# A change to a kernel

A Trainium2 kernel in Tile. Each change is traced through the code before it is run; then its result is given, and at the end why.

## The inputs

From the reference program:

~~~python
kernel_name = 'mk_conv_preact_d2_conv_nchw64_07db83'
~~~

The reference program's inputs, by name, type and shape:

~~~text
x: float32 [4, 64, 256, 256]
L0_conv_w_in: float32 [510, 64]
L0_conv_w_dw: float32 [170, 1, 3, 3]
L0_conv_fft_weight: float32 [170, 1, 1, 8, 5]
L0_conv_w_out: float32 [64, 170]
L1_conv_ln1_g: float32 [2, 64]
L1_conv_ln1_b: float32 [2, 64]
L1_conv_lam_re: float32 [2, 64]
L1_conv_lam_im: float32 [2, 64]
L1_conv_B_re: float32 [2, 64, 64]
L1_conv_B_im: float32 [2, 64, 64]
L1_conv_C_re: float32 [2, 64, 128]
L1_conv_C_im: float32 [2, 64, 128]
L1_conv_D: float32 [2, 64]
L1_conv_log_step: float32 [2, 64]
L1_conv_ln2_g: float32 [2, 64]
L1_conv_ln2_b: float32 [2, 64]
L1_conv_ff_enc: float32 [2, 64, 64]
L1_conv_ff_dec: float32 [2, 64, 64]
L1_conv_fusion_w: float32 [64, 128]
L1_conv_fusion_b: float32 [64]
~~~

## The kernel

This version passes the check below. Parts that the changes do not touch are left out, as marked.

~~~python
import math
from contextlib import ExitStack
import numpy as np
import concourse.bass as bass
import concourse.tile as tile
from concourse import mybir
from concourse._compat import with_exitstack
F32 = mybir.dt.float32
I32 = mybir.dt.int32
AF = mybir.ActivationFunctionType
ALU = mybir.AluOpType
PSUM = bass.MemoryType.PSUM
DRAM = bass.MemoryType.DRAM
C = 64
HID = 170
S = 256
P = 128
GROUPS = (64, 64, 42)
LN_EPS = 1e-5
GN_EPS = 1e-5
R0 = 8
NS0 = S // R0
R1 = 16
NS1 = S // R1
NCH = S * S // 16
SEG = 512
NSEG = NCH // SEG
def _layout(parts):
    at, n = {}, 0
    for name, width in parts:
        at[name] = (n, width)
        n += width
    return at, n
CONST_AT, CONST_N = _layout(
    [("ident", 128), ("swap", 128), ("nswap", 128), ("cen", 128), ("gm", 128), ("q2t", 128),
     ("qi2", 128), ("selt", 128), ("on2", 2), ("sgn", 1)]
)
W0_AT, W0_N = _layout([("gw", 384), ("ow", 384), ("wfr", 340), ("fwt", 170)])
PRM = ("lre", "lim", "lst", "d", "g1", "b1", "g2", "b2")
W1_AT, W1_N = _layout(
    [("bst", 64), ("bsw", 64), ("cf1", 64), ("cf2", 64), ("cb1", 64), ("cb2", 64),
     ("enc", 128), ("dec", 64), ("ft", 64)] + [(n, 1) for n in PRM] + [("fb", 1)]
)
def _constants():
    out = np.zeros((P, CONST_N), np.float64)
    def put(name, a):
        o, w = CONST_AT[name]
        out[: a.shape[0], o : o + w] = a
    eye = np.eye(P)
    swap = np.roll(eye, C, axis=0)
    put("ident", eye)
    put("swap", swap)
    put("nswap", -swap)
    put("cen", eye - np.kron(np.eye(2), np.full((C, C), 1.0 / C)))
    pair = np.kron(np.eye(C // 2), np.ones((2, 2)))
    put("gm", np.kron(np.ones((2, 2)), pair) / 4.0)
    put("on2", np.kron(np.eye(2), np.full((C, 1), 1.0 / C)))
    put("sgn", np.concatenate([-np.ones((C, 1)), np.ones((C, 1))]))
    r, c = np.meshgrid(np.arange(8), np.arange(8), indexing="ij")
    q, sel = [], []
    for k1 in range(8):
        for k2 in range(5):
            own = k1 in (0, 4) and k2 in (0, 4)
            if k2 in (0, 4) and k1 > 4:
                continue
            w = np.zeros(40)
            w[k1 * 5 + k2] += 0.5
            w[((8 - k1) % 8 if k2 in (0, 4) else k1) * 5 + k2] += 0.5
            ang = 2 * np.pi * (k1 * r + k2 * c) / 8
            q.append(np.cos(ang).ravel() / 8 * (1 if own else math.sqrt(2)))
            sel.append(w)
            if not own:
                q.append(np.sin(ang).ravel() / 8 * math.sqrt(2))
                sel.append(w)
    q, sel = np.array(q), np.array(sel)
    assert q.shape == (64, 64) and np.allclose(q @ q.T, np.eye(64))
    q = q.reshape(64, 8, 8)
    q2t = np.zeros((8, 2, 8, 2, 64))
    for pc in range(2):
        q2t[:, pc, :, pc, :] = q.transpose(1, 2, 0)
    q2t = q2t.reshape(128, 128)
    put("q2t", q2t)
    qi2 = q2t.reshape(4, 2, 16, 128).transpose(3, 1, 0, 2)
    put("qi2", qi2.reshape(128, 128))
    put("selt", np.concatenate([sel, sel]).T)
    return out.astype(np.float32)
@with_exitstack
def tile_kernel(ctx: ExitStack, tc: tile.TileContext, x, cst, w0, winp, wdwp, w1, out):
    nc = tc.nc
    nb = x.shape[0]
    def new(pool, shape, tag, bufs=None, dt=F32):
        return pool.tile(shape, dt, tag=tag, name=tag, **({} if bufs is None else {"bufs": bufs}))
    cpool = ctx.enter_context(tc.tile_pool(name="const", bufs=1))
    dpool = ctx.enter_context(tc.tile_pool(name="scratch", bufs=1, space=DRAM))
    gpool = ctx.enter_context(tc.tile_pool(name="gn", bufs=2))
    ct = new(cpool, [P, CONST_N], "ct")
    nc.sync.dma_start(out=ct, in_=cst)
    def con(name):
        o, w = CONST_AT[name]
        return ct[:, o : o + w]
    ident, swap, nswap = con("ident"), con("swap"), con("nswap")
    mhalf = new(cpool, [P, 32], "mhalf")
    nc.vector.memset(mhalf, -0.5)
    x1d = [new(dpool, [C, S, S], f"x1d{b}") for b in range(nb)]
    moments2 = [new(cpool, [P, 2], f"mv2_{b}") for b in range(nb)]
    def group_norm(mv, psum, tag, keep):
        ps = new(psum, [P, 512], tag)
        nc.tensor.matmul(ps[:, 0:1], lhsT=con("gm"), rhs=mv[:, 0:1], start=True, stop=True)
        nm = new(gpool, [P, 1], f"nm{keep}")
        nc.vector.tensor_scalar(nm, ps[:, 0:1], -1.0, None, ALU.mult)
        dev = new(gpool, [P, 1], "dev")
        nc.vector.tensor_tensor(dev, mv[:, 0:1], nm, ALU.add)
        var = new(gpool, [P, 1], "var")
        nc.vector.scalar_tensor_tensor(var, dev, dev, mv[:, 1:2], ALU.mult, ALU.add)
        ps2 = new(psum, [P, 512], tag)
        nc.tensor.matmul(ps2[:, 0:1], lhsT=con("gm"), rhs=var, start=True, stop=True)
        ve = new(gpool, [P, 1], "ve")
        nc.vector.tensor_scalar(ve, ps2[:, 0:1], GN_EPS, None, ALU.add)
        rs = new(gpool, [P, 1], f"rs{keep}")
        nc.gpsimd.tensor_tensor(rs, ve, mhalf[:, 0:1], ALU.pow)
        return nm, rs
    def normalise(o, i, nm, rs):
        nc.gpsimd.tensor_scalar(o, i, nm, rs, ALU.add, ALU.mult)
    with ExitStack() as l0:
        wp = l0.enter_context(tc.tile_pool(name="w0", bufs=1))
        ld = l0.enter_context(tc.tile_pool(name="ld0", bufs=2))
        wk = l0.enter_context(tc.tile_pool(name="wk0", bufs=2))
        pp = l0.enter_context(tc.tile_pool(name="ps0", bufs=2, space=PSUM))
        w0t = new(wp, [P, W0_N], "w0t")
        nc.sync.dma_start(out=w0t, in_=w0)
        def wt0(name):
            o, w = W0_AT[name]
            return w0t[:, o : o + w]
        gw = wt0("gw").rearrange("p (g m) -> p g m", g=3)
        ow = wt0("ow").rearrange("p (g m) -> p g m", g=3)
        sw = new(wp, [P, 18, P], "sw")
        with tc.tile_pool(name="prep0", bufs=1) as prep:
            dw = new(prep, [P, 18 * P], "dw")
            nc.sync.dma_start(out=sw.rearrange("p a b -> p (a b)"), in_=winp)
            nc.sync.dma_start(out=dw, in_=wdwp)
            nc.vector.tensor_tensor(sw.rearrange("p a b -> p (a b)"), sw.rearrange("p a b -> p (a b)"), dw, ALU.mult)
        wsp = new(wp, [P, 2, HID], "wsp")
        ps = new(pp, [P, 512], "f1", 1)
        nc.tensor.matmul(ps[:, :HID], lhsT=con("selt")[0:40, :], rhs=wt0("fwt")[0:40, :], start=True, stop=True)
        for k in range(2):
            nc.vector.tensor_copy(wsp[:, k, :], ps[:, :HID])
        def stat_chunk(b, s, stats):
            t = new(ld, [P, 4 * S], "sx", 3)
            for h in range(2):
                nc.sync.dma_start(
                    out=t[h * C : (h + 1) * C, :].rearrange("p (r w) -> p r w", r=4),
                    in_=x[b, :, h * 128 + s * 4 : h * 128 + s * 4 + 4, :],
                )
            for h in range(2):
                nc.vector.bn_stats(stats[:, 2 * s + h, :], t[:, h * 512 : (h + 1) * 512])
        out_stats = {}
        def load(b, s, nm, rs):
            if s == 0:
                out_stats[b] = new(wk, [P, 2 * NS0, 6], "stats2")
            r0 = s * R0
            er = new(ld, [P, 4, S], "er")
            pr = new(ld, [P, R0, 128], "pr")
            at = new(ld, [P, 5, S + 2], "at")
            for k in range(2):
                h = slice(k * C, (k + 1) * C)
                nc.sync.dma_start(out=pr[h], in_=x[b, :, r0 : r0 + R0, k * 128 : (k + 1) * 128])
            for k in range(2):
                h = slice(k * C, (k + 1) * C)
                lo = 1 if (s == 0 and k == 0) else 0
                hi = 4 if (s == NS0 - 1 and k == 1) else 5
                f = r0 - 1 + k + 2 * lo
                nc.sync.dma_start(out=at[h, lo:hi, 1 : S + 1], in_=x[b, :, f : f + 2 * (hi - lo) - 1 : 2, :])
                nc.sync.dma_start(out=er[h], in_=x[b, :, r0 + k : r0 + R0 : 2, :])
            pn = new(wk, [P, 8, R0, 16], "pn")
            normalise(pn, pr.rearrange("p r (j c) -> p j r c", c=16), nm, rs)
            nc.gpsimd.memset(at[:, :, 0 : S + 2 : S + 1], 0.0)
            lo, hi = (1 if s == 0 else 0), (4 if s == NS0 - 1 else 5)
            normalise(at[:, lo:hi, 1 : S + 1], at[:, lo:hi, 1 : S + 1], nm, rs)
            if s == 0:
                nc.gpsimd.memset(at[0:C, 0, 1 : S + 1], 0.0)
                normalise(at[C:P, 0, 1 : S + 1], at[C:P, 0, 1 : S + 1], nm[C:P], rs[C:P])
            if s == NS0 - 1:
                nc.gpsimd.memset(at[C:P, 4, 1 : S + 1], 0.0)
                normalise(at[0:C, 4, 1 : S + 1], at[0:C, 4, 1 : S + 1], nm[0:C], rs[0:C])
            en = new(wk, [P, 4, S], "en")
            normalise(en, er, nm, rs)
            hw = new(wk, [P, 8, 2, HID], "hw")
            return {"er": er, "at": at, "pn": pn, "en": en, "hw": hw, "b": b, "s": s, "stats2": out_stats[b]}
        def spec1(t, j):
            ps = new(pp, [P, 512], "f1", 1)
            nc.tensor.matmul(ps[:, : 2 * HID], lhsT=t["pn"][:, j].rearrange("p r c -> p (r c)"), rhs=wt0("wfr"), start=True, stop=True)
            hs = new(wk, [P, 2 * HID], "hs", 3)
            nc.scalar.copy(hs, ps[:, : 2 * HID])
            t["hs", j] = hs
        def spec2(t, j):
            ps = new(pp, [P, 512], "f2", 1)
            nc.tensor.matmul(ps[:, : 2 * HID], lhsT=con("q2t"), rhs=t.pop(("hs", j)), start=True, stop=True)
            nc.vector.tensor_tensor(
                t["hw"][:, j], ps[:, : 2 * HID].rearrange("p (k c) -> p k c", k=2), wsp, ALU.mult
            )
        def spectral(t):
            for j in range(8):
                spec1(t, j)
                if j:
                    spec2(t, j - 1)
                yield
            spec2(t, 7)
            yield
        def conv(t, half, g):
            c0 = half * 128
            ps = new(pp, [P, 4, 128], "sp")
            def tap(side, dx, first=False, last=False):
                nc.tensor.matmul(
                    ps, lhsT=sw[:, (g * 2 + side) * 3 + dx, :],
                    rhs=t["at"][:, side : side + 4, c0 + dx : c0 + dx + 128], start=first, stop=last,
                )
            tap(0, 0, first=True)
            n = GROUPS[g]
            for j in range(8):
                for o in range(2):
                    nc.tensor.matmul(
                        ps[o * C : o * C + n, :, j * 16 : (j + 1) * 16],
                        lhsT=t["hw"][:, j, half, g * C : g * C + n],
                        rhs=con("qi2")[:, o * C : (o + 1) * C].rearrange("p (m c) -> p m c", m=4),
                        start=False, stop=False,
                    )
            for side, dx in ((0, 1), (0, 2), (1, 0), (1, 1)):
                tap(side, dx)
            tap(1, 2, last=True)
            pg = new(pp, [P, 4, 128], "gate")
            nc.tensor.matmul(pg, lhsT=gw[:, g, :], rhs=t["en"][:, :, c0 : c0 + 128], start=True, stop=True)
            ge = new(wk, [P, 4, 128], "ge")
            nc.scalar.activation(ge, pg, AF.Gelu)
            fu = new(wk, [P, 4, 128], "fu")
            nc.vector.tensor_tensor(fu, ps, ge, ALU.mult)
            t["fu", half, g] = fu
        def project(t, half, g):
            if g == 0:
                t["po"] = new(pp, [P, 4, 128], "po")
            po = t["po"]
            nc.tensor.matmul(po, lhsT=ow[:, g, :], rhs=t.pop(("fu", half, g)), start=(g == 0), stop=(g == 2))
            if g < 2:
                return
            if half == 0:
                t["x1"] = new(wk, [P, 4, S], "x1")
            c0 = half * 128
            o = t["x1"][:, :, c0 : c0 + 128]
            nc.vector.tensor_tensor(o, po, t["er"][:, :, c0 : c0 + 128], ALU.add)
            nc.vector.bn_stats(t["stats2"][:, 2 * t["s"] + half, :], o)
            if half == 1:
                if t["s"] == NS0 - 1:
                    moments(moments2[t["b"]], t["stats2"])
                r0 = t["s"] * R0
                for k in range(2):
                    nc.sync.dma_start(
                        out=x1d[t["b"]][:, r0 + k : r0 + R0 : 2, :], in_=t["x1"][k * C : (k + 1) * C]
                    )
        def moments(mv, stats):
            nc.vector.bn_aggr(mv, stats.rearrange("p a b -> p (a b)"))
            return mv
        stats1 = new(wk, [P, 2 * NS0, 6], "stats1")
        for s in range(NS0):
            stat_chunk(0, s, stats1)
        norm = group_norm(moments(new(gpool, [P, 2], "mv"), stats1), pp, "gate", "1")
        cur = load(0, 0, *norm)
        for _ in spectral(cur):
            pass
        lag = None
        nxt_stats = None
        for b in range(nb):
            for s in range(NS0):
                if b + 1 < nb:
                    if s == 0:
                        nxt_stats = new(wk, [P, 2 * NS0, 6], "stats1")
                    stat_chunk(b + 1, s, nxt_stats)
                if s + 1 < NS0:
                    nxt = load(b, s + 1, *norm)
                elif b + 1 < nb:
                    norm = group_norm(moments(new(gpool, [P, 2], "mv"), nxt_stats), pp, "gate", "1")
                    nxt = load(b + 1, 0, *norm)
                else:
                    nxt = None
                steps = spectral(nxt) if nxt is not None else iter(())
                for half in range(2):
                    for g in range(3):
                        conv(cur, half, g)
                        if lag is not None:
                            project(*lag)
                        lag = (cur, half, g)
                        for _ in range(1 if g else 2):
                            next(steps, None)
                for _ in steps:
                    pass
                cur = nxt
        project(*lag)
    NA, NB = (16, 8), (33, 25)
    wda = [new(dpool, [P, NA[d] * P], f"wda{d}") for d in range(2)]
    wdb = [new(dpool, [P, NB[d] * P], f"wdb{d}") for d in range(2)]
    fxd = [new(dpool, [NS1, 2, P, 8 * S], f"fxd{b}") for b in range(nb)]
    prm = [new(cpool, [P, 9], f"prm{d}") for d in range(2)]
    decay = [new(cpool, [P, 1], f"decay{d}") for d in range(2)]
# ... lines 302 to 306 left out
    TS, TT, STT = nc.vector.tensor_scalar, nc.vector.tensor_tensor, nc.vector.scalar_tensor_tensor
    MAGIC = 12582912.0
    def par(d, name):
        k = (PRM + ("fb",)).index(name)
        return prm[d][:, k : k + 1]
    with ExitStack() as l1w:
        sp = l1w.enter_context(tc.tile_pool(name="prep1", bufs=1))
        pp = l1w.enter_context(tc.tile_pool(name="psw", bufs=4, space=PSUM))
        n_tmp = [0]
        def tmp(n=1, dt=F32):
            n_tmp[0] += 1
            return new(sp, [P, n], f"tmp{n_tmp[0]}", None, dt)
        def exp(v):
            a, n, r, p = tmp(), tmp(), tmp(), tmp()
# ... lines 321 to 337 left out
        def sincos(v):
# ... lines 339 to 342 left out
            rest = 2 * math.pi - 6.28125
            mid = float(np.float32(round(rest * 2**21) / 2**21))
            STT(r, n, -mid, r, ALU.mult, ALU.add)
            STT(r, n, -(rest - mid), r, ALU.mult, ALU.add)
# ... lines 347 to 353 left out
        def cmul(o_r, o_i, a_r, a_i, b_r, b_i):
            n = a_r.shape[-1]
            u, v = new(sp, [P, 256], "cm_u"), new(sp, [P, 256], "cm_v")
            TS(u[:, :n], a_i, b_i, None, ALU.mult)
            TS(v[:, :n], a_i, b_r, None, ALU.mult)
            STT(o_r, a_r, b_r, u[:, :n], ALU.mult, ALU.subtract)
            STT(o_i, a_r, b_i, v[:, :n], ALU.mult, ALU.add)
        def mul(a, b):
            o = tmp()
            TT(o, a, b, ALU.mult)
            return o
# ... lines 365 to 367 left out
        for d in range(2):
            wt = new(sp, [P, W1_N], "w1t")
            nc.sync.dma_start(out=wt, in_=w1[d])
            def w(name):
                o, n = W1_AT[name]
                return wt[:, o : o + n]
# ... lines 374 to 383 left out
            TT(step[d], mag, mag, ALU.mult)
            pr, pi = new(sp, [P, 17], "pr"), new(sp, [P, 17], "pi")
            nc.vector.memset(pr[:, 0:1], 1.0)
            nc.vector.memset(pi[:, 0:1], 0.0)
            nc.vector.tensor_copy(pr[:, 1:2], lbr)
            nc.vector.tensor_copy(pi[:, 1:2], lbi)
            for n in (1, 2, 4, 8):
                o = slice(n + 1, 2 * n + 1)
                cmul(pr[:, o], pi[:, o], pr[:, 1 : n + 1], pi[:, 1 : n + 1], pr[:, n : n + 1], pi[:, n : n + 1])
            nr, den, di = tmp(), mul(lre, lre), tmp()
            TS(nr, lbr, -1.0, None, ALU.add)
# ... lines 395 to 400 left out
            qr, qi = mul(qr, di), mul(qi, di)
            wr, wi = new(sp, [P, 17], "wr"), new(sp, [P, 17], "wi")
            cmul(wr, wi, pr, pi, qr, qi)
            def cols(tag):
                return new(sp, [P, 8], tag + "r"), new(sp, [P, 8], tag + "i")
            er, ei = new(sp, [P, 9], "pher"), new(sp, [P, 9], "phei")
            nc.vector.memset(er[:, 0:1], 1.0)
            nc.vector.memset(ei[:, 0:1], 0.0)
            cmul(er[:, 1:2], ei[:, 1:2], cs, sn, cs, sn)
            for n in (1, 2, 4):
                o = slice(n + 1, 2 * n + 1)
                cmul(er[:, o], ei[:, o], er[:, 1 : n + 1], ei[:, 1 : n + 1], er[:, n : n + 1], ei[:, n : n + 1])
            (e1r, e1i), (e2r, e2i), (ar, ai), (br, bi) = cols("ea"), cols("eb"), cols("ca"), cols("cb")
            cmul(e1r, e1i, er[:, 0:8], ei[:, 0:8], lbr, lbi)
            cmul(e2r, e2i, e1r, e1i, lbr, lbi)
            eneg = new(sp, [P, 8], "eneg")
            TS(eneg, ei[:, 1:9], -1.0, None, ALU.mult)
            cmul(ar, ai, er[:, 1:9], eneg, qr, qi)
            cmul(br, bi, ar, ai, lbr, lbi)
            (sr, si_), (dr, di_) = cols("su"), cols("di")
            for o, w_, op in ((sr, wr, ALU.add), (si_, wi, ALU.add), (dr, wr, ALU.subtract), (di_, wi, ALU.subtract)):
                TT(o, w_[:, 15:7:-1], w_[:, 0:8], op)
                TS(o, o, 0.5, None, ALU.mult)
# ... lines 424 to 433 left out
            ur, ui = r, i
            turns = new(sp, [P, 2, SEG], "turns")
            co, si = turns[:, 0], turns[:, 1]
            nc.vector.memset(co[:, 0:1], 1.0)
            nc.vector.memset(si[:, 0:1], 0.0)
            n = 1
            while n < SEG:
# ... lines 441 to 444 left out
                n *= 2
            TS(si, si, con("sgn"), None, ALU.mult)
            nc.sync.dma_start(out=turnd[d], in_=turns)
            su = tmp()
            TT(su, ui, con("sgn"), ALU.mult)
            TS(rot[d], ident, ur, None, ALU.mult)
            STT(rot[d], nswap, su, rot[d], ALU.mult, ALU.add)
            bsw = new(sp, [P, C], "bsw")
            TS(bsw, w("bsw"), con("sgn"), None, ALU.mult)
            u = new(sp, [P, C], "gu")
            def gmat(o, r, i):
                TS(u, w("bst"), r, None, ALU.mult)
                STT(o, bsw, i, u, ALU.mult, ALU.add)
            gx, gl = new(sp, [P, 7, C], "gx"), new(sp, [P, 7, C], "gl")
            gs, gd = new(sp, [P, 8, C], "gs"), new(sp, [P, 8, C], "gd")
            gb = new(sp, [P, 2, C], "gb")
            for j in range(7):
                gmat(gx[:, j], ar[:, j : j + 1], ai[:, j : j + 1])
# ... lines 463 to 466 left out
            for j in range(2):
                gmat(gb[:, j], wr[:, j : j + 1], wi[:, j : j + 1])
            wta = new(sp, [P, 16, P], "wta")
            wtb = new(sp, [P, 33, P], "wtb")
            def turned(o, *halves):
                ps = new(pp, [P, 512], "pw")
                for h, m in enumerate(halves):
                    nc.tensor.matmul(ps[h * C : (h + 1) * C, :P], lhsT=m, rhs=ident, start=True, stop=True)
                nc.vector.tensor_copy(o, ps[:, :P])
            for k, g in enumerate((gs, gd)):
                if d == 1:
                    for r in range(4):
                        turned(wta[:, k * 4 + r], g[:, 2 * r], g[:, 2 * r + 1])
                else:
                    for q in range(8):
                        turned(wta[:, k * 8 + q], g[:, q], g[:, q])
            nc.sync.dma_start(out=wda[d], in_=wta[:, : NA[d]].rearrange("p a b -> p (a b)"))
            for j in range(7):
                if d == 1:
                    turned(wtb[:, j], *((gl[:, j], gx[:, j]) if j < 4 else (gx[:, j], gl[:, j])))
                else:
                    turned(wtb[:, j], gl[:, j], gl[:, j])
                    turned(wtb[:, 7 + j], gx[:, j], gx[:, j])
            at_w = 7 if d == 1 else 14
            at_e = 9 if d == 1 else 17
            e0 = new(sp, [P, 2, C], "e0")
            c1, c2 = new(sp, [P, C], "c1"), new(sp, [P, C], "c2")
            for f, (n1, n2) in enumerate((("cf1", "cf2"), ("cb1", "cb2"))):
                TS(c1, w(n1), con("sgn"), -2.0, ALU.mult, ALU.mult)
                TS(c2, w(n2), -2.0, None, ALU.mult)
                def emat(o, r, i):
                    TS(u, c1, r, None, ALU.mult)
                    STT(o, c2, i, u, ALU.mult, ALU.add)
                emat(e0[:, f, :], pr[:, 0:1], pi[:, 0:1])
                for j in range(8):
                    for p, (r, i) in enumerate(((e1r, e1i), (e2r, e2i))):
                        h = 1 - p if (d == 1 and j >= 4) else p
                        emat(wtb[:, at_e + 8 * f + j, h * C : (h + 1) * C], r[:, j : j + 1], i[:, j : j + 1])
            dd = new(sp, [P, P], "dd")
            TS(dd, ident, par(d, "d"), None, ALU.mult)
            def inner(ps, hi, ho, kind):
                terms = ((0, 0), (0, 1)) if kind == 0 else ((1, kind - 1),)
                for n, (j, f) in enumerate(terms):
                    nc.tensor.matmul(
                        ps[hi * C : (hi + 1) * C, ho * C : (ho + 1) * C], lhsT=gb[:, j], rhs=e0[:, f, :],
                        start=(n == 0), stop=(n == len(terms) - 1),
                    )
# ... lines 514 to 550 left out
    stp = ctx.enter_context(tc.tile_pool(name="states", bufs=1))
# ... lines 552 to 556 left out
    def rows_of(s):
        for k in range(2):
            for hi in range(2):
                yield slice(k * C, (k + 1) * C), slice(4 * hi, 4 * hi + 4), s * R1 + 8 * hi + (k ^ hi)
    def along_columns(t, off, s):
        return t[:, off : off + NCH].rearrange("p (g q s) -> p s q g", g=16, q=16)[:, s]
    def along_rows(t, off, s, hi):
        o = off + s * S + hi * 128
        v = t[:, o : o + 128].rearrange("p (r k g) -> p k r g", r=4, k=2)
        return v[:, ::-1] if hi else v
    def variance(psv, i, sq):
        for k in range(4):
            nc.tensor.matmul(
                psv[:, (i * 4 + k) * 2 : (i * 4 + k) * 2 + 2], lhsT=sq[:, k * P : (k + 1) * P],
                rhs=con("on2"), start=True, stop=True,
            )
    def rstd(wk, psv):
        ve, r = new(wk, [P, 32], "ve"), new(wk, [P, 32], "rs")
        nc.vector.tensor_scalar(ve, psv[:, :32], LN_EPS, None, ALU.add)
        nc.gpsimd.tensor_tensor(r, ve, mhalf, ALU.pow)
        w = new(wk, [P, 32, C], "rw", 1)
        nc.vector.tensor_copy(w, r.unsqueeze(2).to_broadcast([P, 32, C]))
        return w
    def spread(ps, r, i):
        for k in range(4):
            n = (i * 4 + k) * 2
            nc.tensor.transpose(ps[:, k * P : (k + 1) * P], r[:, n : n + 2].rearrange("p a c -> p (a c)"), ident)
    def pass_a(b):
        with ExitStack() as es:
            wp = es.enter_context(tc.tile_pool(name="wa", bufs=1))
            ld = es.enter_context(tc.tile_pool(name="lda", bufs=2))
            wk = es.enter_context(tc.tile_pool(name="wka", bufs=2))
            pp = es.enter_context(tc.tile_pool(name="psa", bufs=2, space=PSUM))
# ... lines 590 to 599 left out
            def load(s):
                t = new(ld, [P, 8, S], "x")
                for h, r, row in rows_of(s):
                    nc.sync.dma_start(out=t[h, r], in_=x1d[b][:, row : row + 7 : 2, :])
                return t
# ... lines 605 to 689 left out
    def scan():
        with ExitStack() as es:
            wk = es.enter_context(tc.tile_pool(name="wks", bufs=3))
            pp = es.enter_context(tc.tile_pool(name="pss", bufs=2, space=PSUM))
            wp = es.enter_context(tc.tile_pool(name="ws", bufs=1))
# ... lines 695 to 699 left out
            def view(d, f, k):
                if f == 0:
                    return sf[d][:, 1 + k * SEG : 1 + (k + 1) * SEG]
                return sb[d][:, NCH - (k + 1) * SEG : NCH - k * SEG][:, ::-1]
            def turn(v, d, mat, tag):
                t1, t2 = new(wk, [P, SEG], f"{tag}1"), new(wk, [P, SEG], f"{tag}2")
                nc.vector.tensor_tensor(t1, v, turns[d][:, 0], ALU.mult)
                nc.gpsimd.tensor_tensor(t2, v, turns[d][:, 1], ALU.mult)
                ps = new(pp, [P, SEG], f"p{tag}")
                nc.tensor.matmul(ps, lhsT=ident, rhs=t1, start=True, stop=False)
                nc.tensor.matmul(ps, lhsT=mat, rhs=t2, start=False, stop=True)
                return ps
            todo = [(k, d, f) for k in range(NSEG) for d, f in chains]
            turned, scanned = {}, {}
            def step_scan(k, d, f):
                y = new(wk, [P, SEG], "y")
                nc.vector.tensor_tensor_scan(
                    y, decay[d].to_broadcast([P, SEG]), turned.pop((k, d, f)), init[d, f] if k else 0.0, ALU.mult, ALU.add
                )
                if k + 1 < NSEG:
                    ps = new(pp, [P, 512], "pi")
                    nc.tensor.matmul(ps[:, 0:1], lhsT=rot[d], rhs=y[:, SEG - 1 : SEG], start=True, stop=True)
                    init[d, f] = new(wk, [P, 1], f"in{d}{f}", 2)
                    nc.vector.tensor_copy(init[d, f], ps[:, 0:1])
                scanned[k, d, f] = y
            def step_back(k, d, f):
                ps = turn(scanned.pop((k, d, f)), d, nswap, "o")
                nc.scalar.copy(view(d, f, k), ps)
# ... lines 728 to 735 left out
    def pass_b(b):
        with ExitStack() as es:
            wp = es.enter_context(tc.tile_pool(name="wb", bufs=1))
            ld = es.enter_context(tc.tile_pool(name="ldb", bufs=2))
            wk = es.enter_context(tc.tile_pool(name="wkb", bufs=2))
            pp = es.enter_context(tc.tile_pool(name="psb", bufs=2, space=PSUM))
# ... lines 742 to 744 left out
            def load(s, d):
                fx = new(ld, [P, 8 * S], "fx", 3)
                nc.sync.dma_start(out=fx, in_=fxd[b][s, d])
                return fx
            def load_acc(s):
                t = new(ld, [P, 8, S], "acc", 2)
                for h, r, row in rows_of(s):
                    nc.sync.dma_start(out=t[h, r], in_=x1d[b][:, row : row + 7 : 2, :])
                return t
            def both(j, last):
                return slice(j, last + 1 - j, last - 2 * j) if 2 * j < last else slice(j, last - 1 - j, last - 2 * j)
            def carry(u):
                d, s = u["d"], u["s"]
                u["st"] = st = new(wk, [P, 8, 512], "st")
                if d == 1:
                    for f, t in enumerate((sf[1], sb[1])):
                        nc.scalar.copy(st[:, 0, f * 256 : (f + 1) * 256].rearrange("p (q g) -> p q g", q=16), along_columns(t, f, s))
                    return
                v = st[:, 0].rearrange("p (k f r g) -> p f k r g", k=2, f=2, r=8)
                for f, t in enumerate((sf[0], sb[0])):
                    for hi in range(2):
                        nc.scalar.copy(v[:, f, :, 4 * hi : 4 * hi + 4], along_rows(t, f, s, hi))
# ... lines 767 to 826 left out
            def centre(u, i):
                ps = new(pp, [P, 512], "px", 3)
                nc.tensor.matmul(ps, lhsT=con("cen"), rhs=u.pop(("xr", i)), start=True, stop=True)
                xc, sq = new(wk, [P, 512], "xc", 6), new(wk, [P, 512], "sq")
                nc.scalar.copy(xc, ps)
                nc.scalar.activation(sq, ps, AF.Square)
                u["xc", i], u["sq", i] = xc, sq
            def moment(u, i):
                if i == 0:
                    u["pv"] = new(pp, [P, 512], "pv", 1)
                variance(u["pv"], i, u.pop(("sq", i)))
                if i == 3:
                    u["r"] = rstd(wk, u["pv"])
            def scale(u, i):
                ps = new(pp, [P, 512], "px", 3)
                spread(ps, u["r"], i)
                z = new(wk, [P, 512], "z")
                nc.vector.tensor_tensor(z, u.pop(("xc", i)), ps, ALU.mult)
                u["z", i] = z
# ... lines 846 to 867 left out
            def unit(n):
                s, d = order[n]
                units.append({"s": s, "d": d, "fx": load(s, d)})
# ... lines 871 to 899 left out
def _arrays(i):
# ... lines 901 to 903 left out
    def at0(name):
        o, w = W0_AT[name]
        return w0[:, o : o + w]
    gw, ow = at0("gw").reshape(2, C, 3, 2, C), at0("ow").reshape(2, C, 3, 2, C)
    wfr = at0("wfr").reshape(2, C, 2, HID)
    winp = np.zeros((2, C, 3, 2, 3, 2, C), np.float32)
    wdwp = np.zeros((2, C, 3, 2, 3, 2, C), np.float32)
# ... lines 911 to 929 left out
    for d in range(2):
        def put(name, *halves):
            o, w = W1_AT[name]
            for h, a in enumerate(halves):
                w1[d, h * C : (h + 1) * C, o : o + w] = a
# ... lines 935 to 952 left out
def kernel(**inputs):
# ... lines 954 to 957 left out
    for name, a in _arrays(inputs).items():
        arrays[f"in_{name}_dram"] = a
        args.append(nc.dram_tensor(f"in_{name}_dram", a.shape, mybir.dt.from_np(a.dtype), kind="ExternalInput").ap())
    shape = arrays["in_x_dram"].shape
    args.append(nc.dram_tensor("out_0_dram", shape, F32, kind="ExternalOutput").ap())
# ... lines 963 to 967 left out
~~~

## The check

Each version is built for the chip and then run in the instruction-level simulator with its race detector on. The run must end, and the outputs must be finite and agree with the reference within bounds. A version can fail by a data race, a semaphore race, a deadlock, NaN or inf, wrong values, a read of memory that it has not written, or a refusal by the build. The simulator fills memory that was never written with NaN and refuses most reads of bytes that still belong to an earlier tile. Tile gives a tile its slot at its first write; tiles of one tag take their slots in the order in which the code first writes them, while other ready work may be reordered; a deadlock over slots is found when the kernel is built.

## Change 1, to the kernel above

~~~diff
--- before.py
+++ after.py
@@ -33,7 +33,7 @@
     return at, n
 CONST_AT, CONST_N = _layout(
     [("ident", 128), ("swap", 128), ("nswap", 128), ("cen", 128), ("gm", 128), ("q2t", 128),
-     ("qi2", 128), ("selt", 128), ("on2", 2), ("sgn", 1)]
+     ("qi2", 128), ("qa", 64), ("selt", 128), ("on2", 2), ("sgn", 1)]
 )
 W0_AT, W0_N = _layout([("gw", 384), ("ow", 384), ("wfr", 340), ("fwt", 170)])
 PRM = ("lre", "lim", "lst", "d", "g1", "b1", "g2", "b2")
@@ -74,13 +74,11 @@
                 sel.append(w)
     q, sel = np.array(q), np.array(sel)
     assert q.shape == (64, 64) and np.allclose(q @ q.T, np.eye(64))
-    q = q.reshape(64, 8, 8)
-    q2t = np.zeros((8, 2, 8, 2, 64))
+    put("q2t", np.kron(np.eye(2), q.T))
+    put("qa", np.concatenate([q, q]))
+    qi2 = np.zeros((2, 64, 2, 4, 2, 8))
     for pc in range(2):
-        q2t[:, pc, :, pc, :] = q.transpose(1, 2, 0)
-    q2t = q2t.reshape(128, 128)
-    put("q2t", q2t)
-    qi2 = q2t.reshape(4, 2, 16, 128).transpose(3, 1, 0, 2)
+        qi2[pc, :, :, :, pc] = q.reshape(64, 4, 2, 8).transpose(0, 2, 1, 3)
     put("qi2", qi2.reshape(128, 128))
     put("selt", np.concatenate([sel, sel]).T)
     return out.astype(np.float32)
@@ -103,8 +101,9 @@
     nc.vector.memset(mhalf, -0.5)
     x1d = [new(dpool, [C, S, S], f"x1d{b}") for b in range(nb)]
     moments2 = [new(cpool, [P, 2], f"mv2_{b}") for b in range(nb)]
-    def group_norm(mv, psum, tag, keep):
-        ps = new(psum, [P, 512], tag)
+    def group_norm(mv, psum, tag, keep, bank=(512,)):
+        ps = new(psum, [P, *bank], tag)
+        ps = ps[:, 0] if len(bank) > 1 else ps
         nc.tensor.matmul(ps[:, 0:1], lhsT=con("gm"), rhs=mv[:, 0:1], start=True, stop=True)
         nm = new(gpool, [P, 1], f"nm{keep}")
         nc.vector.tensor_scalar(nm, ps[:, 0:1], -1.0, None, ALU.mult)
@@ -112,7 +111,8 @@
         nc.vector.tensor_tensor(dev, mv[:, 0:1], nm, ALU.add)
         var = new(gpool, [P, 1], "var")
         nc.vector.scalar_tensor_tensor(var, dev, dev, mv[:, 1:2], ALU.mult, ALU.add)
-        ps2 = new(psum, [P, 512], tag)
+        ps2 = new(psum, [P, *bank], tag)
+        ps2 = ps2[:, 0] if len(bank) > 1 else ps2
         nc.tensor.matmul(ps2[:, 0:1], lhsT=con("gm"), rhs=var, start=True, stop=True)
         ve = new(gpool, [P, 1], "ve")
         nc.vector.tensor_scalar(ve, ps2[:, 0:1], GN_EPS, None, ALU.add)
@@ -125,7 +125,8 @@
         wp = l0.enter_context(tc.tile_pool(name="w0", bufs=1))
         ld = l0.enter_context(tc.tile_pool(name="ld0", bufs=2))
         wk = l0.enter_context(tc.tile_pool(name="wk0", bufs=2))
-        pp = l0.enter_context(tc.tile_pool(name="ps0", bufs=2, space=PSUM))
+        pp = l0.enter_context(tc.tile_pool(name="ps0", bufs=1, space=PSUM))
+        pt = l0.enter_context(tc.tile_pool(name="ps0t", bufs=2, space=PSUM))
         w0t = new(wp, [P, W0_N], "w0t")
         nc.sync.dma_start(out=w0t, in_=w0)
         def wt0(name):
@@ -133,17 +134,42 @@
             return w0t[:, o : o + w]
         gw = wt0("gw").rearrange("p (g m) -> p g m", g=3)
         ow = wt0("ow").rearrange("p (g m) -> p g m", g=3)
-        sw = new(wp, [P, 18, P], "sw")
+        ga, oa = new(wp, [P, P], "ga"), new(wp, [P, C], "oa")
+        for h in range(2):
+            p = slice(h * C, (h + 1) * C)
+            nc.vector.tensor_copy(ga[p].rearrange("p (g m) -> p g m", g=2), gw[p, 0:2, p])
+            nc.vector.tensor_copy(oa[p], ow[p, h, p])
+        sw = new(wp, [P, 3, 3, P], "sw")
+        xb = new(wp, [P, P], "xb")
+        taps = new(wp, [P, 9], "taps")
         with tc.tile_pool(name="prep0", bufs=1) as prep:
-            dw = new(prep, [P, 18 * P], "dw")
-            nc.sync.dma_start(out=sw.rearrange("p a b -> p (a b)"), in_=winp)
+            wi, dw = new(prep, [P, 18 * P], "wi"), new(prep, [P, 18 * P], "dw")
+            nc.sync.dma_start(out=wi, in_=winp)
             nc.sync.dma_start(out=dw, in_=wdwp)
-            nc.vector.tensor_tensor(sw.rearrange("p a b -> p (a b)"), sw.rearrange("p a b -> p (a b)"), dw, ALU.mult)
-        wsp = new(wp, [P, 2, HID], "wsp")
-        ps = new(pp, [P, 512], "f1", 1)
-        nc.tensor.matmul(ps[:, :HID], lhsT=con("selt")[0:40, :], rhs=wt0("fwt")[0:40, :], start=True, stop=True)
-        for k in range(2):
-            nc.vector.tensor_copy(wsp[:, k, :], ps[:, :HID])
+            wv, dv = (t.rearrange("p (g s x o n) -> p g s x o n", g=3, s=2, x=3, o=2) for t in (wi, dw))
+            lo, hi, every = slice(0, C), slice(C, P), slice(0, P)
+            for g in range(2):
+                for kind, p, side, o in ((0, every, 0, 0), (1, every, 1, 1), (2, lo, 1, 0), (2, hi, 0, 1)):
+                    nc.vector.tensor_tensor(
+                        sw[p, kind, :, g * C : (g + 1) * C], wv[p, g, side, :, o, :], dv[p, g, side, :, o, :], ALU.mult
+                    )
+            nc.vector.memset(xb, 0.0)
+            for o, p in enumerate((lo, hi)):
+                nc.vector.tensor_copy(xb[p, p], wv[p, 2, 0, 0, o, :])
+            wdv = wdwp.rearrange("p (g s x o n u) -> p g s x o n u", g=3, s=2, x=3, o=2, u=1)
+            for dy in range(3):
+                for dx in range(3):
+                    for k in range(2):
+                        nc.sync.dma_start(
+                            out=taps[k * C : (k + 1) * C, dy * 3 + dx : dy * 3 + dx + 1],
+                            in_=wdv[(dy % 2) * C, 2, dy // 2, dx, 0],
+                        )
+        wsp = new(wp, [P, HID], "wsp")
+        ps = new(pt, [P, 2, 512], "two")
+        nc.tensor.matmul(ps[:, 0, :HID], lhsT=con("selt")[0:40, :], rhs=wt0("fwt")[0:40, :], start=True, stop=True)
+        nc.vector.tensor_copy(wsp, ps[:, 0, :HID])
+        fr = new(pp, [P, 4, 128], "fr")
+        nc.vector.memset(fr, 0.0)
         def stat_chunk(b, s, stats):
             t = new(ld, [P, 4 * S], "sx", 3)
             for h in range(2):
@@ -153,14 +179,14 @@
                 )
             for h in range(2):
                 nc.vector.bn_stats(stats[:, 2 * s + h, :], t[:, h * 512 : (h + 1) * 512])
-        out_stats = {}
+        out_stats, last_at = {}, {}
         def load(b, s, nm, rs):
             if s == 0:
                 out_stats[b] = new(wk, [P, 2 * NS0, 6], "stats2")
             r0 = s * R0
-            er = new(ld, [P, 4, S], "er")
+            er = new(ld, [P, 4, S], "er", 3)
             pr = new(ld, [P, R0, 128], "pr")
-            at = new(ld, [P, 5, S + 2], "at")
+            at = new(ld, [P, 5, S + 2], "at", 3)
             for k in range(2):
                 h = slice(k * C, (k + 1) * C)
                 nc.sync.dma_start(out=pr[h], in_=x[b, :, r0 : r0 + R0, k * 128 : (k + 1) * 128])
@@ -171,8 +197,8 @@
                 f = r0 - 1 + k + 2 * lo
                 nc.sync.dma_start(out=at[h, lo:hi, 1 : S + 1], in_=x[b, :, f : f + 2 * (hi - lo) - 1 : 2, :])
                 nc.sync.dma_start(out=er[h], in_=x[b, :, r0 + k : r0 + R0 : 2, :])
-            pn = new(wk, [P, 8, R0, 16], "pn")
-            normalise(pn, pr.rearrange("p r (j c) -> p j r c", c=16), nm, rs)
+            pn = new(wk, [P, 16, R0, 8], "pn")
+            normalise(pn, pr.rearrange("p r (j c) -> p j r c", c=8), nm, rs)
             nc.gpsimd.memset(at[:, :, 0 : S + 2 : S + 1], 0.0)
             lo, hi = (1 if s == 0 else 0), (4 if s == NS0 - 1 else 5)
             normalise(at[:, lo:hi, 1 : S + 1], at[:, lo:hi, 1 : S + 1], nm, rs)
@@ -184,66 +210,155 @@
                 normalise(at[0:C, 4, 1 : S + 1], at[0:C, 4, 1 : S + 1], nm[0:C], rs[0:C])
             en = new(wk, [P, 4, S], "en")
             normalise(en, er, nm, rs)
-            hw = new(wk, [P, 8, 2, HID], "hw")
-            return {"er": er, "at": at, "pn": pn, "en": en, "hw": hw, "b": b, "s": s, "stats2": out_stats[b]}
-        def spec1(t, j):
-            ps = new(pp, [P, 512], "f1", 1)
-            nc.tensor.matmul(ps[:, : 2 * HID], lhsT=t["pn"][:, j].rearrange("p r c -> p (r c)"), rhs=wt0("wfr"), start=True, stop=True)
-            hs = new(wk, [P, 2 * HID], "hs", 3)
-            nc.scalar.copy(hs, ps[:, : 2 * HID])
-            t["hs", j] = hs
-        def spec2(t, j):
-            ps = new(pp, [P, 512], "f2", 1)
-            nc.tensor.matmul(ps[:, : 2 * HID], lhsT=con("q2t"), rhs=t.pop(("hs", j)), start=True, stop=True)
+            xat, xen = new(wk, [P, 5, S + 2], "xat"), new(wk, [P, 4, S + 2], "xen")
+            for t in (xat, xen):
+                nc.gpsimd.memset(t[:, :, 0 : S + 2 : S + 1], 0.0)
+            return {
+                "er": er, "at": at, "pn": pn, "en": en, "b": b, "s": s, "stats2": out_stats[b], "xat": xat, "xen": xen,
+                "hw": new(wk, [P, 2, 8, HID], "hw"),
+            }
+        TRIPLES = ((0, 3), (3, 6), (6, 8))
+        def spec1(t, i):
+            j0, j1 = TRIPLES[i]
+            ps = new(pt, [P, 2, 512], "two")
+            for j in range(j0, j1):
+                for h in range(2):
+                    p = slice(h * C, (h + 1) * C)
+                    nc.tensor.matmul(
+                        ps[:, h, (j - j0) * HID : (j - j0 + 1) * HID],
+                        lhsT=t["pn"][p, 2 * j : 2 * j + 2].rearrange("p j r c -> p (j r c)"),
+                        rhs=wt0("wfr")[p, h * HID : (h + 1) * HID], start=True, stop=True,
+                    )
+            n = (j1 - j0) * HID
+            hs = new(wk, [P, 2, 3 * HID], "hs")
+            nc.scalar.copy(hs[:, :, :n], ps[:, :, :n])
+            t["hs", i] = hs
+        def spec2(t, i):
+            j0, j1 = TRIPLES[i]
+            n = (j1 - j0) * HID
+            hs = t.pop(("hs", i))
+            ps = new(pt, [P, 2, 512], "two")
+            for h in range(2):
+                nc.tensor.matmul(ps[:, h, :n], lhsT=con("q2t"), rhs=hs[:, h, :n], start=True, stop=True)
+            for h in range(2):
+                nc.vector.tensor_tensor(
+                    t["hw"][:, h, j0:j1], ps[:, h, :n].rearrange("p (j c) -> p j c", c=HID),
+                    wsp.unsqueeze(1).to_broadcast([P, j1 - j0, HID]), ALU.mult,
+                )
+        def inputs_b(t, name, src, lo):
+            ps = new(pt, [P, 2, 512], "two").rearrange("p q (r c) -> p (q r) c", c=S)
+            for i in range(2):
+                nc.tensor.matmul(ps[:, 2 * i : 2 * i + 2], lhsT=xb, rhs=src[:, 2 * i : 2 * i + 2], start=True, stop=True)
+            nc.scalar.copy(t[name][:, lo : lo + 4, 1 : S + 1], ps)
+        def pairs_b(t):
+            b, s = t["b"], t["s"]
+            if s == 0:
+                ps = new(pt, [P, 2, 512], "two").rearrange("p q (r c) -> p (q r) c", c=S)
+                nc.tensor.matmul(ps[:, 0], lhsT=xb, rhs=t["at"][:, 0, 1 : S + 1], start=True, stop=True)
+                nc.scalar.copy(t["xat"][:, 0, 1 : S + 1], ps[:, 0])
+            else:
+                nc.scalar.copy(t["xat"][:, 0], last_at[b][:, 4])
+            inputs_b(t, "xat", t["at"][:, 1:5, 1 : S + 1], 1)
+            last_at[b] = t["xat"]
+        def conv_a(t, half):
+            c0 = half * 128
+            pg = new(pt, [P, 2, 512], "two")
+            for k in range(2):
+                p = slice(k * C, (k + 1) * C)
+                nc.tensor.matmul(pg[:, k], lhsT=ga[p], rhs=t["en"][p, :, c0 : c0 + 128], start=True, stop=True)
+            ge = new(wk, [P, 2, 8, 64], "ge")
+            for k in range(2):
+                nc.scalar.activation(
+                    ge[:, :, k::2].rearrange("p q m c -> p m q c"), pg[:, k].rearrange("p (m q c) -> p m q c", m=4, q=2), AF.Gelu
+                )
+            ps = new(pp, [P, 2, 8, 64], "sp")
+            pv = ps.rearrange("p q (m k) c -> p q k m c", k=2)
+            def pairs(dx):
+                for k in range(2):
+                    for q in range(2):
+                        c = c0 + q * 64 + dx
+                        nc.tensor.matmul(
+                            pv[:, q, k], lhsT=sw[:, k, dx, :], rhs=t["at"][:, k : k + 4, c : c + 64],
+                            start=(dx == 0 and k == 0), stop=False,
+                        )
+            done = []
+            def halves(turn):
+                ins = []
+                for dx in range(3):
+                    for k in range(2):
+                        p, q = slice(k * C, (k + 1) * C), k ^ turn
+                        c = c0 + q * 64 + dx
+                        ins.append(nc.tensor.matmul(
+                            pv[:, q, k], lhsT=sw[p, 2, dx, :], rhs=t["at"][p, 1 - k : 5 - k, c : c + 64],
+                            start=False, stop=False,
+                        ))
+                for jj in range(4):
+                    for pc in range(2):
+                        p, q = slice(pc * C, (pc + 1) * C), pc ^ turn
+                        ins.append(nc.tensor.matmul(
+                            ps[:, q, :, jj * 16 + pc * 8 : jj * 16 + pc * 8 + 8], lhsT=t["hw"][p, half, jj + 4 * q, 0:128],
+                            rhs=con("qa")[p].rearrange("p (r c) -> p r c", r=8), start=False, stop=(turn == 1 and jj == 3),
+                        ))
+                for a in done:
+                    for i in ins[:2]:
+                        tc.add_manual_dep(
+                            i.ins, a.ins.name, mybir.DependencyInfo(mybir.DependencyClass.Sync, mybir.DependencyReason.DATA),
+                            reason="banks change hands",
+                        )
+                done[:] = ins[-2:]
+            pairs(0)
+            halves(0)
+            pairs(1)
+            pairs(2)
+            halves(1)
+            fu = new(wk, [P, 2, 8, 64], "fu", 3)
             nc.vector.tensor_tensor(
-                t["hw"][:, j], ps[:, : 2 * HID].rearrange("p (k c) -> p k c", k=2), wsp, ALU.mult
+                fu.rearrange("p q r c -> p (q r c)"), ps.rearrange("p q r c -> p (q r c)"), ge, ALU.mult
             )
-        def spectral(t):
-            for j in range(8):
-                spec1(t, j)
-                if j:
-                    spec2(t, j - 1)
-                yield
-            spec2(t, 7)
-            yield
-        def conv(t, half, g):
-            c0 = half * 128
-            ps = new(pp, [P, 4, 128], "sp")
-            def tap(side, dx, first=False, last=False):
-                nc.tensor.matmul(
-                    ps, lhsT=sw[:, (g * 2 + side) * 3 + dx, :],
-                    rhs=t["at"][:, side : side + 4, c0 + dx : c0 + dx + 128], start=first, stop=last,
-                )
-            tap(0, 0, first=True)
-            n = GROUPS[g]
+            t["fu", half] = fu
+        def inverse_b(t, half):
+            if half == 0:
+                t["acc"] = new(wk, [P, 4, S], "acc", 1)
+            n = HID - 128
             for j in range(8):
                 for o in range(2):
                     nc.tensor.matmul(
-                        ps[o * C : o * C + n, :, j * 16 : (j + 1) * 16],
-                        lhsT=t["hw"][:, j, half, g * C : g * C + n],
+                        fr[o * C : o * C + n, :, j * 16 : (j + 1) * 16], lhsT=t["hw"][:, half, j, 128:HID],
                         rhs=con("qi2")[:, o * C : (o + 1) * C].rearrange("p (m c) -> p m c", m=4),
-                        start=False, stop=False,
+                        start=True, stop=True,
                     )
-            for side, dx in ((0, 1), (0, 2), (1, 0), (1, 1)):
-                tap(side, dx)
-            tap(1, 2, last=True)
-            pg = new(pp, [P, 4, 128], "gate")
-            nc.tensor.matmul(pg, lhsT=gw[:, g, :], rhs=t["en"][:, :, c0 : c0 + 128], start=True, stop=True)
-            ge = new(wk, [P, 4, 128], "ge")
-            nc.scalar.activation(ge, pg, AF.Gelu)
-            fu = new(wk, [P, 4, 128], "fu")
-            nc.vector.tensor_tensor(fu, ps, ge, ALU.mult)
-            t["fu", half, g] = fu
-        def project(t, half, g):
-            if g == 0:
-                t["po"] = new(pp, [P, 4, 128], "po")
-            po = t["po"]
-            nc.tensor.matmul(po, lhsT=ow[:, g, :], rhs=t.pop(("fu", half, g)), start=(g == 0), stop=(g == 2))
-            if g < 2:
-                return
+            c0 = half * 128
+            nc.vector.scalar_tensor_tensor(
+                t["acc"][:, :, c0 : c0 + 128], t["xat"][:, 0:4, c0 : c0 + 128], taps[:, 0:1], fr, ALU.mult, ALU.add
+            )
+        def gate_b(t):
+            ps = new(pt, [P, 2, 512], "two").rearrange("p q (r c) -> p (q r) c", c=S)
+            for i in range(2):
+                nc.tensor.matmul(ps[:, 2 * i : 2 * i + 2], lhsT=gw[:, 2, :], rhs=t["en"][:, 2 * i : 2 * i + 2, :], start=True, stop=True)
+            t["geb"] = new(wk, [P, 4, S], "geb")
+            nc.scalar.activation(t["geb"], ps, AF.Gelu)
+        def tap_b(t, k):
+            dy, dx = k // 3, k % 3
+            src = (t["xat"][:, 0:4], t["xen"], t["xat"][:, 1:5])[dy]
+            nc.vector.scalar_tensor_tensor(
+                t["acc"], src[:, :, dx : dx + S], taps[:, k : k + 1], t["acc"], ALU.mult, ALU.add
+            )
+        def fuse_b(t):
+            t["fub"] = new(wk, [P, 4, S], "fub", 1)
+            nc.vector.tensor_tensor(t["fub"], t["acc"], t["geb"], ALU.mult)
+        def project(t, half):
+            po = new(pp, [P, 4, 128], "po")
+            c0 = half * 128
+            nc.tensor.matmul(po, lhsT=ow[:, 2, :], rhs=t["fub"][:, :, c0 : c0 + 128], start=True, stop=False)
+            fu = t.pop(("fu", half)).rearrange("p q (m k) c -> p q k m c", k=2)
+            for q in range(2):
+                for k in range(2):
+                    nc.tensor.matmul(
+                        po[k * C : (k + 1) * C, :, q * 64 : (q + 1) * 64], lhsT=oa, rhs=fu[:, q, k],
+                        start=False, stop=(q == 1),
+                    )
             if half == 0:
                 t["x1"] = new(wk, [P, 4, S], "x1")
-            c0 = half * 128
             o = t["x1"][:, :, c0 : c0 + 128]
             nc.vector.tensor_tensor(o, po, t["er"][:, :, c0 : c0 + 128], ALU.add)
             nc.vector.bn_stats(t["stats2"][:, 2 * t["s"] + half, :], o)
@@ -258,14 +373,32 @@
         def moments(mv, stats):
             nc.vector.bn_aggr(mv, stats.rearrange("p a b -> p (a b)"))
             return mv
+        def norm_of(stats):
+            return group_norm(moments(new(gpool, [P, 2], "mv"), stats), pt, "two", "1", (2, 512))
+        def prepare(t):
+            spec1(t, 0)
+            yield
+            pairs_b(t)
+            spec2(t, 0)
+            yield
+            spec1(t, 1)
+            yield
+            inputs_b(t, "xen", t["en"], 0)
+            spec2(t, 1)
+            yield
+            spec1(t, 2)
+            gate_b(t)
+            yield
+            spec2(t, 2)
+            yield
         stats1 = new(wk, [P, 2 * NS0, 6], "stats1")
         for s in range(NS0):
             stat_chunk(0, s, stats1)
-        norm = group_norm(moments(new(gpool, [P, 2], "mv"), stats1), pp, "gate", "1")
+        norm = norm_of(stats1)
         cur = load(0, 0, *norm)
-        for _ in spectral(cur):
+        for _ in prepare(cur):
             pass
-        lag = None
+        prev = None
         nxt_stats = None
         for b in range(nb):
             for s in range(NS0):
@@ -276,23 +409,35 @@
                 if s + 1 < NS0:
                     nxt = load(b, s + 1, *norm)
                 elif b + 1 < nb:
-                    norm = group_norm(moments(new(gpool, [P, 2], "mv"), nxt_stats), pp, "gate", "1")
+                    norm = norm_of(nxt_stats)
                     nxt = load(b + 1, 0, *norm)
                 else:
                     nxt = None
-                steps = spectral(nxt) if nxt is not None else iter(())
-                for half in range(2):
-                    for g in range(3):
-                        conv(cur, half, g)
-                        if lag is not None:
-                            project(*lag)
-                        lag = (cur, half, g)
-                        for _ in range(1 if g else 2):
-                            next(steps, None)
+                steps = prepare(nxt) if nxt is not None else iter(())
+                inverse_b(cur, 0)
+                conv_a(cur, 0)
+                next(steps, None)
+                next(steps, None)
+                inverse_b(cur, 1)
+                for k in (1, 2, 3, 4):
+                    tap_b(cur, k)
+                if prev is not None:
+                    project(prev, 0)
+                next(steps, None)
+                conv_a(cur, 1)
+                for k in (5, 6):
+                    tap_b(cur, k)
+                next(steps, None)
+                if prev is not None:
+                    project(prev, 1)
+                for k in (7, 8):
+                    tap_b(cur, k)
+                fuse_b(cur)
                 for _ in steps:
                     pass
-                cur = nxt
-        project(*lag)
+                prev, cur = cur, nxt
+        for half in range(2):
+            project(prev, half)
     NA, NB = (16, 8), (33, 25)
     wda = [new(dpool, [P, NA[d] * P], f"wda{d}") for d in range(2)]
     wdb = [new(dpool, [P, NB[d] * P], f"wdb{d}") for d in range(2)]
~~~

### Trace

1. Hunks in order.
- Constants: adds `qa`; `q2t` becomes block-diagonal; `qi2` is built anew, still as (pc, freq) × (o, m, pc, col).
- `group_norm` gains `bank`, using `ps[:, 0]` of a two-bank tile.
- PSUM pools: `pp` bufs 1 (tags `fr`, `sp`, `po`), `pt` bufs 2 (tag `two`).
- Setup: new `ga`, `oa`, `sw` [P,3,3,P], `xb`, `taps`, `wsp` [P,HID], `fr` with one memset.
- `load`: `er`, `at` get 3 slots; `pn` [P,16,8,8]; new `xat`, `xen`; `hw` [P,2,8,HID].
- New `spec1/2`, `inputs_b`, `pairs_b`, `conv_a`, `inverse_b`, `gate_b`, `tap_b`, `fuse_b`, `project`.
- `prepare` and the main loop: `project` lags one whole strip.

2. PSUM. `two` is 2 banks × 2 slots = 4, `fr` 1, `sp` [2,8,64] fp32 = 4 KiB = 2, `po` 1. Total 8 of 8 banks.

3. SBUF per partition, in bytes. `ld`: sx 12288, er 12288, pr 8192, at 3×5160≈15552; sum 48320. `wk`: stats1 and stats2 6144, pn 8192, en 8192, xat ≈10368, xen ≈8320, hw 21760, hs 8160, ge 8192, fu 12288, acc 4096, geb 8192, fub 4096, x1 8192; sum ≈116200. `wp`: w0t 5112, ga, oa, xb 1280, sw 4608, wsp 680; ≈11800. `ct` 1091×4 = 4364. `prep` 18432. Total ≈199200 against about 212992, so it fits by roughly 13 KiB.

4. Operands. `gw[p, 0:2, p]` and `ow[p, h, p]` take the diagonal 64-blocks on matching partitions. `wv`, `dv` slices share the start partition. In the `taps` DMA, `wdv[(dy % 2) * C, 2, dy // 2, dx, 0]` has shape (64, 1), matching the destination. The old layout gives, for output o=0, (k0, side0) = dy0, (k1, side0) = dy1, (k0, side1) = dy2, which is this index. The filling of `winp`, `wdwp` in `_arrays` is left out.

5. Taps of `conv_a`. `at[k, i]` is row r0−1+k+2i. Output parity 0, row r0+2m: `pairs` reads `at[:, 0:4]` (dy0, dy1) with kind 0; dy2 is low half, rows 1:5, which is `1 - k : 5 - k` at k=0 with `(2, lo, 1, 0)`. Parity 1: `at[:, 1:5]` gives dy1, dy2 with kind 1; dy0 is high half, rows 0:4, with `(2, hi, 0, 1)`. All agree. `q = k ^ turn` covers both q over two turns.

6. Written-bits in `sp`. Bank q is `ps[:, q]`. `start` is set at dx=0, k=0 once per bank; k=1 finds clear bits and overwrites rows of the other parity. The Trainium skill page "PSUM — Partial Sum Buffer" states this idiom works for disjoint columns. Later matmuls accumulate. In `po`, the first matmul covers the whole bank with `start=True`. In `fr` every matmul has `start=True` and nothing accumulates; partitions 42–63 and 106–127 keep the memset zeros, and `xb` columns and taps there come from the zero-initialised arrays.

7. Row tiles into one bank. The same page says two row tiles may not write one bank together. `spec1` and `pg` send half h to bank h. In `halves(0)` rows 0–63 write bank 0 and rows 64–127 bank 1, for taps and for pc alike; `halves(1)` swaps. `done` holds jj=3, pc=0 and 1, the last write of each row tile, and the first two matmuls of turn 1 get a Sync edge on both. Between turns stand full 128-row `pairs`, which share PE rows with both halves. The next strip's `sp` waits on the `fu` read. Whether the race detector accepts full-to-half transitions without an edge rests on unprinted builder behaviour; by the stated rule the different-row-tile case is closed by the edge.

8. Spectral indices. `pn[p, 2j:2j+2]` gives output partitions (pc, r, c), patch 2j+pc, matching the rows of block-diagonal `q2t`. `hw[p, half, jj + 4q]` lands at column q·64 + jj·16 + pc·8, equal to j·16 + pc·8. `ps[:, q]` rows run (m k) = r 0..7, as in `qa`. `qi2` uses r = 2m+o. `ge[:, :, k::2]` places parity k at r = 2m+k. `n` ≤ 510 fits a bank. The columns of `ga` and the partitions of `oa` and `fu` are all ordered as (group, channel).

9. Group 2 taps. dy0 for parity o is row r0+o+2m−1 = `xat[o, m]`, dy1 is `xen`, dy2 is `xat[o, m+1]`. For s>0, row 0 is copied from `last_at[b][:, 4]`, which is r0'+7+k = r0−1+k, pad columns included. At the last strip `at[C:P, 4]` is zeroed, at s=0 `at[0:C, 0]`. Tap 0 of both halves writes `acc` before `tap_b(1)` reads all S columns.

10. Slots with bufs 2, strip s as `cur`. `xat`/`xen` of s+1 take the slots of s−1, whose readers lie in iteration s−1. `hw`, `en`, `geb` behave likewise; the readers of `pn` lie one iteration earlier. `er(s+1)` with 3 slots takes that of s−2, projected in iteration s−1. `fu`: order fu(s,0), project(s−1,0), fu(s,1). fu(s,0) joins fu(s−1,0) and fu(s−1,1): 3 live. fu(s,1) takes the slot of fu(s−1,0), already consumed. `fub(s)` with 1 slot follows `project(prev, 1)`. `acc(s)` follows `fuse_b(s−1)`.

11. `stats2` across batches, 2 slots. `out_stats[b+1]` is first written at project(b+1, 0); `stats2(b−1)` ended at its `moments`. `stats1` and `nm1`/`rs1` alternate over 2 slots, with the old ones read only earlier in program order.

12. Tag `two`, 2 slots. Each tile's readers are coded in the same function right after its matmuls, so none stays open across another allocation. `hs` has 2 slots and at most one is pending. In `group_norm`, `ps` is read into `nm` before `ps2` exists. No slot cycle forms. `prepare` has six yields; four are stepped inline and the rest drain after `fuse_b`, so `xen` (fourth step), `geb` and `hw[:, :, 6:8]` of `nxt` are complete before it becomes `cur`.

13. Operand legality. Each VectorE op has at most one PSUM tensor input (`fr`, `ps`, `po`). `scalar.copy` and Gelu read two banks, and the Trainium skill page "Advanced Engine Details and Errata" allows several banks in one instruction. Matmul outputs in `inputs_b` are 2×256 = 512 inside one bank. The `fu` multiply mixes flat views with the four-dimensional `ge` of equal count and order; the printed lines do not show whether the builder demands equal shapes. The `taps` source strides are unit in `n`, with last dim 1. ScalarE writes to `xat` interiors and GpSimd writes to pads are tracked by Tile.

14. Weighing. No index, written-bit, unwritten-read or slot fault follows from the printed lines. Remaining risks, ranked: a builder refusal of the mixed shapes in step 13, then a bank conflict in `sp`. The riskiest new access is the half-row writes into `sp` when the banks swap, closed by the `tc.add_manual_dep(...)` Sync edges on `ins[:2]`. The version is expected to pass.

Verdict before the run: it passes the check (chance of passing: 66 in 100).

### Result

The version failed with a data race.

~~~text
PsumBankConflict: PSUM bank conflict (core 0): PE WRITE(sp_450) and the earlier PE WRITE(sp_450) both use PSUM bank 2, partitions 0-31, and nothing orders them: the earlier instruction is PE instruction #68 and engine PE is only synchronized with PE instructions through #41. PSUM collision: two Tensor Engine matmuls from different row tiles (stationary operands at SBUF partitions 64 and 0, tiling mode 64x128) write the same PSUM bank quadrant (partitions 0-127 and 0-127) without ordering. The PE array runs different row tiles of one tiling mode concurrently; on trn2 this is NRT error 1004 (PSUM_COLLISION) at 4 or more fp32 columns per matmul and silently wrong sums at 1-2 columns.
Prior Instruction I-468 :  PE Matmult out=[dt.float32@sp_450_set+568:[[1024, 128], [64, 8], [1, 8]]] in=[dt.float32@ct_63_set+70720:[[1091, 64], [1, 64]], dt.float32@hw_343_set+175270:[[2720, 64], [1, 128]]] start_tensor_calc=False stop_tensor_calc=False tile_size=(64, 128) tile_position=(64, 0) 
Current Instruction I-477 :  PE Matmult out=[dt.float32@sp_450_set+512:[[1024, 128], [128, 4], [1, 64]]] in=[dt.float32@at_324_set+322:[[1290, 64], [258, 4], [1, 64]], dt.float32@sw_98_set+768:[[1152, 64], [1, 128]]] start_tensor_calc=False stop_tensor_calc=False tile_size=(64, 128) tile_position=(0, 0) 
~~~

## Trying a fix

The earlier I-468, PE #68, is the last matmul of `halves(0)`: `hw` rows 64 up, offset 568 = 512 + 3·16 + 8, so `q` = 1, `jj` = 3, `pc` = 1. The current I-477 opens `halves(1)`: `sw` and `at` rows 0 up, offset 512, also `q` = 1. The eight `pairs` matmuls between them did not order them, and PE is synchronized only through #41, so the `tc.add_manual_dep` edge gave no completion wait. `q = k ^ turn` and `pc ^ turn` make the row tiles swap banks. A repair must keep each bank to one row tile. Making the bank the row parity does so for the taps, where half `k` feeds only parity `k`. Patches feed both parities, so they go full height through `qi2`, as in `inverse_b`. `ge`, `fu` and `project` follow that layout.

~~~diff
--- before.py
+++ after.py
@@ -267,53 +267,35 @@
                 p = slice(k * C, (k + 1) * C)
                 nc.tensor.matmul(pg[:, k], lhsT=ga[p], rhs=t["en"][p, :, c0 : c0 + 128], start=True, stop=True)
-            ge = new(wk, [P, 2, 8, 64], "ge")
+            ge = new(wk, [P, 2, 4, 128], "ge")
             for k in range(2):
-                nc.scalar.activation(
-                    ge[:, :, k::2].rearrange("p q m c -> p m q c"), pg[:, k].rearrange("p (m q c) -> p m q c", m=4, q=2), AF.Gelu
-                )
-            ps = new(pp, [P, 2, 8, 64], "sp")
-            pv = ps.rearrange("p q (m k) c -> p q k m c", k=2)
+                nc.scalar.activation(ge[:, k], pg[:, k].rearrange("p (m c) -> p m c", m=4), AF.Gelu)
+            ps = new(pp, [P, 2, 4, 128], "sp")
             def pairs(dx):
+                c = c0 + dx
                 for k in range(2):
-                    for q in range(2):
-                        c = c0 + q * 64 + dx
-                        nc.tensor.matmul(
-                            pv[:, q, k], lhsT=sw[:, k, dx, :], rhs=t["at"][:, k : k + 4, c : c + 64],
-                            start=(dx == 0 and k == 0), stop=False,
-                        )
-            done = []
-            def halves(turn):
-                ins = []
-                for dx in range(3):
-                    for k in range(2):
-                        p, q = slice(k * C, (k + 1) * C), k ^ turn
-                        c = c0 + q * 64 + dx
-                        ins.append(nc.tensor.matmul(
-                            pv[:, q, k], lhsT=sw[p, 2, dx, :], rhs=t["at"][p, 1 - k : 5 - k, c : c + 64],
-                            start=False, stop=False,
-                        ))
-                for jj in range(4):
-                    for pc in range(2):
-                        p, q = slice(pc * C, (pc + 1) * C), pc ^ turn
-                        ins.append(nc.tensor.matmul(
-                            ps[:, q, :, jj * 16 + pc * 8 : jj * 16 + pc * 8 + 8], lhsT=t["hw"][p, half, jj + 4 * q, 0:128],
-                            rhs=con("qa")[p].rearrange("p (r c) -> p r c", r=8), start=False, stop=(turn == 1 and jj == 3),
-                        ))
-                for a in done:
-                    for i in ins[:2]:
-                        tc.add_manual_dep(
-                            i.ins, a.ins.name, mybir.DependencyInfo(mybir.DependencyClass.Sync, mybir.DependencyReason.DATA),
-                            reason="banks change hands",
-                        )
-                done[:] = ins[-2:]
+                    nc.tensor.matmul(
+                        ps[:, k], lhsT=sw[:, k, dx, :], rhs=t["at"][:, k : k + 4, c : c + 128],
+                        start=(dx == 0), stop=(dx == 2),
+                    )
             pairs(0)
-            halves(0)
+            for dx in range(3):
+                c = c0 + dx
+                for k in range(2):
+                    p = slice(k * C, (k + 1) * C)
+                    nc.tensor.matmul(
+                        ps[:, k], lhsT=sw[p, 2, dx, :], rhs=t["at"][p, 1 - k : 5 - k, c : c + 128],
+                        start=False, stop=False,
+                    )
+            for j in range(8):
+                for o in range(2):
+                    nc.tensor.matmul(
+                        ps[:, o, :, j * 16 : (j + 1) * 16], lhsT=t["hw"][:, half, j, 0:128],
+                        rhs=con("qi2")[:, o * C : (o + 1) * C].rearrange("p (m c) -> p m c", m=4),
+                        start=False, stop=False,
+                    )
             pairs(1)
             pairs(2)
-            halves(1)
-            fu = new(wk, [P, 2, 8, 64], "fu", 3)
-            nc.vector.tensor_tensor(
-                fu.rearrange("p q r c -> p (q r c)"), ps.rearrange("p q r c -> p (q r c)"), ge, ALU.mult
-            )
+            fu = new(wk, [P, 2, 4, 128], "fu", 3)
+            nc.vector.tensor_tensor(fu, ps, ge, ALU.mult)
             t["fu", half] = fu
         def inverse_b(t, half):
@@ -351,11 +333,7 @@
             c0 = half * 128
             nc.tensor.matmul(po, lhsT=ow[:, 2, :], rhs=t["fub"][:, :, c0 : c0 + 128], start=True, stop=False)
-            fu = t.pop(("fu", half)).rearrange("p q (m k) c -> p q k m c", k=2)
-            for q in range(2):
-                for k in range(2):
-                    nc.tensor.matmul(
-                        po[k * C : (k + 1) * C, :, q * 64 : (q + 1) * 64], lhsT=oa, rhs=fu[:, q, k],
-                        start=False, stop=(q == 1),
-                    )
+            fu = t.pop(("fu", half))
+            for k in range(2):
+                nc.tensor.matmul(po[k * C : (k + 1) * C], lhsT=oa, rhs=fu[:, k], start=False, stop=True)
             if half == 0:
                 t["x1"] = new(wk, [P, 4, S], "x1")
~~~

Bank 0 of `sp` now takes half-height writes only from rows 0-63 and bank 1 only from rows 64-127, so no two half-height row tiles share a bank. Each bank starts and stops with a 512-column matmul. Tile sizes stay the same, 8 PSUM banks in all. The mapping of `qi2` is that of `inverse_b`. New risk: a slip in the relaid parity, or a later value, slot or bank fault that the first conflict hid. A pass is more likely than not. Chance of passing: 77 in 100.

The patched version passed the check.

The run confirms that keeping the half-height writes of each bank of `sp` to one row tile ends the conflict; it was not run on a chip. The patch cures the fault. It is not the only possible repair, as "must keep each bank to one row tile" has it: the rule asks for synchronisation, so a real completion wait between the two row tiles would also meet it. It gives up the side-by-side half-height patch products, which now run full height against the zero blocks of `qi2`, while the taps keep their halves. `qa` is left filled and unread, and can go. The relaid `ge`, `fu` and `project` were tested only together with the rest.

## Why change 1 failed

The message and the Trainium skill page "PSUM — Partial Sum Buffer" give the rule: software must synchronise different row tiles of one tiling mode that write the same PSUM bank quadrant. Before the change, each matmul into `sp` spanned all 128 rows, so there was one row tile. The page also has matmuls complete in program order; whether this pair can overlap across eight full-row matmuls is unsettled, and so is harm on a chip (not run).

The trace in hindsight. Step 7 reached the right pair and closed it wrongly: "by the stated rule the different-row-tile case is closed by the edge". It assumed that a `Sync` edge becomes a semaphore wait, without checking the engines at its ends: both `ins[:2]` and `done` hold `nc.tensor.matmul` results. The remark that `pairs` "share PE rows with both halves" also counted as cover; the checker gave it none. Step 14 repeated the error and ranked the conflict second.

The fault it ranked first, the mixed shapes of the `fu` multiply in step 13, was not refused: the failing version built and reached the simulator. The full-to-half transitions doubted in step 7 have no added edge in the patched version either, and it passed. The bank sum of step 2 recounts correctly. The SBUF sum of step 3 is close: `xen` takes 8256 bytes, not about 8320, and small tiles such as `mhalf` are not counted.

To carry over. Where matmuls from different row tiles take turns on one PSUM bank and a manual dependency is meant to order them, check the engines at both ends of the edge. An edge from TensorE to TensorE left this pair unsynchronised; keeping the half-height writes of each bank to one row tile removed the need for it.
